# Early staging of the first head pair of attention step 1 in memory shared with the routed expert weights, with those weights loaded later

A Trainium2 kernel in raw Bass, reviewed for correctness before it was run.

## The reference

~~~python
import numpy as np
import jax
import jax.numpy as jnp
def _softmax(x, axis=-1):
    return jax.nn.softmax(x, axis=axis)
def _gelu(x):
    return jax.nn.gelu(x, approximate=True)
def _silu(x):
    return jax.nn.silu(x)
def _sigmoid(x):
    return jax.nn.sigmoid(x)
def _layernorm(x, axis=-1, eps=1e-05):
    m = jnp.mean(x, axis=axis, keepdims=True)
    v = jnp.var(x, axis=axis, keepdims=True)
    return (x - m) / jnp.sqrt(v + eps)
def _scatter_add(tgt, idx, src, axis=0):
    return tgt.at[idx].add(src)
def _segment_sum(src, seg, n):
    return jax.ops.segment_sum(src, seg, n)
kernel_name = 'mk_sandwich_d1_jaxref_r4_061a62'
def setup_inputs(seed: int=0):
    np.random.seed(seed)
    _w = jnp.asarray
    def _L0_attn_setup():
        import math
        import jax, jax.numpy as jnp
        import numpy as np
        def _alibi_slopes(n):
            def pow2_slopes(n):
                start = 2.0 ** (-2.0 ** (-(math.log2(n) - 3)))
                return [start * start ** i for i in range(n)]
            if math.log2(n).is_integer():
                return pow2_slopes(n)
            cp2 = 2 ** math.floor(math.log2(n))
            return pow2_slopes(cp2) + _alibi_slopes(2 * cp2)[0::2][:n - cp2]
        NUM_HEADS = 16
        key = jax.random.key(seed)
        ks = jax.random.split(key, 5)
        B, S, H = (2, 512, 512)
        return {'hidden_states': jax.random.normal(ks[0], (B, S, H), jnp.float32), 'w_qkv': jax.random.normal(ks[1], (H, 3 * H), jnp.float32) * H ** (-0.5), 'b_qkv': jax.random.normal(ks[2], (3 * H,), jnp.float32) * 0.02, 'w_proj': jax.random.normal(ks[3], (H, H), jnp.float32) * H ** (-0.5), 'b_proj': jax.random.normal(ks[4], (H,), jnp.float32) * 0.02}
    _L0_attn_in = _L0_attn_setup()
    def _L0_ffn_setup():
        import jax, jax.numpy as jnp
        import numpy as np
        BS, SLEN, DIM = (2, 512, 512)
        HIDDEN = 352
        E = 8
        TOP_K = 2
        ROUTE_SCALE = 1.0
        def _grouped_swiglu(xr, w1, w2, w3, group_sizes):
            xb = xr.astype(jnp.bfloat16)
            w1t = jnp.swapaxes(w1, 1, 2).astype(jnp.bfloat16)
            w3t = jnp.swapaxes(w3, 1, 2).astype(jnp.bfloat16)
            w2t = jnp.swapaxes(w2, 1, 2).astype(jnp.bfloat16)
            h = jax.nn.silu(jax.lax.ragged_dot(xb, w1t, group_sizes))
            h = h * jax.lax.ragged_dot(xb, w3t, group_sizes)
            return jax.lax.ragged_dot(h, w2t, group_sizes).astype(xr.dtype)
        key = jax.random.key(seed)
        ks = jax.random.split(key, 9)
        s = 0.02
        return {'x': jax.random.normal(ks[0], (BS, SLEN, DIM), jnp.float32), 'gate_w': jax.random.normal(ks[1], (E, DIM), jnp.float32) * s, 'w1': jax.random.normal(ks[2], (E, HIDDEN, DIM), jnp.float32) * s, 'w2': jax.random.normal(ks[3], (E, DIM, HIDDEN), jnp.float32) * s, 'w3': jax.random.normal(ks[4], (E, HIDDEN, DIM), jnp.float32) * s, 'sw1': jax.random.normal(ks[5], (HIDDEN, DIM), jnp.float32) * s, 'sw2': jax.random.normal(ks[6], (DIM, HIDDEN), jnp.float32) * s, 'sw3': jax.random.normal(ks[7], (HIDDEN, DIM), jnp.float32) * s, 'expert_bias': jnp.zeros((E,), jnp.float32)}
    _L0_ffn_in = _L0_ffn_setup()
    _d = {'L0_attn_hidden_states': _L0_attn_in['hidden_states'], 'L0_attn_w_qkv': _L0_attn_in['w_qkv'], 'L0_attn_b_qkv': _L0_attn_in['b_qkv'], 'L0_attn_w_proj': _L0_attn_in['w_proj'], 'L0_attn_b_proj': _L0_attn_in['b_proj'], 'L0_ffn_gate_w': _L0_ffn_in['gate_w'], 'L0_ffn_w1': _L0_ffn_in['w1'], 'L0_ffn_w2': _L0_ffn_in['w2'], 'L0_ffn_w3': _L0_ffn_in['w3'], 'L0_ffn_sw1': _L0_ffn_in['sw1'], 'L0_ffn_sw2': _L0_ffn_in['sw2'], 'L0_ffn_sw3': _L0_ffn_in['sw3'], 'L0_ffn_expert_bias': _L0_ffn_in['expert_bias']}
    _x0 = _d['L0_attn_hidden_states']
    _d['L0_attn_hidden_states'] = jax.random.normal(jax.random.fold_in(jax.random.key(seed), 1), (2, 1024, 512), dtype=_x0.dtype)
    del _x0
    return _d
def reference(L0_attn_hidden_states, L0_attn_w_qkv, L0_attn_b_qkv, L0_attn_w_proj, L0_attn_b_proj, L0_ffn_gate_w, L0_ffn_w1, L0_ffn_w2, L0_ffn_w3, L0_ffn_sw1, L0_ffn_sw2, L0_ffn_sw3, L0_ffn_expert_bias):
    def _L0_attn_ref(hidden_states, w_qkv, b_qkv, w_proj, b_proj):
        import math
        import jax, jax.numpy as jnp
        import numpy as np
        def _alibi_slopes(n):
            def pow2_slopes(n):
                start = 2.0 ** (-2.0 ** (-(math.log2(n) - 3)))
                return [start * start ** i for i in range(n)]
            if math.log2(n).is_integer():
                return pow2_slopes(n)
            cp2 = 2 ** math.floor(math.log2(n))
            return pow2_slopes(cp2) + _alibi_slopes(2 * cp2)[0::2][:n - cp2]
        NUM_HEADS = 16
        B, S, H = hidden_states.shape
        nh = NUM_HEADS
        hd = H // nh
        scale = 1.0 / hd
        qkv = hidden_states @ w_qkv + b_qkv
        q, k, v = jnp.split(qkv, 3, axis=-1)
        q = q.reshape(B, S, nh, hd)
        k = k.reshape(B, S, nh, hd)
        v = v.reshape(B, S, nh, hd)
        scores = jnp.einsum('bqhd,bkhd->bhqk', q, k) * scale
        slopes = jnp.asarray(_alibi_slopes(nh), dtype=scores.dtype)
        pos = jnp.arange(S)
        rel = (pos[None, :] - pos[:, None]).astype(scores.dtype)
        bias = slopes[:, None, None] * rel[None, :, :]
        causal = pos[None, :] <= pos[:, None]
        scores = jnp.where(causal[None, None], scores + bias[None], jnp.finfo(scores.dtype).min)
        attn = jax.nn.softmax(scores, axis=-1)
        out = jnp.einsum('bhqk,bkhd->bqhd', attn, v).reshape(B, S, H)
        return out @ w_proj + b_proj
    def _L0_ffn_ref(x, gate_w, w1, w2, w3, sw1, sw2, sw3, expert_bias):
        import jax, jax.numpy as jnp
        import numpy as np
        BS, SLEN, DIM = (2, 512, 512)
        HIDDEN = 352
        E = 8
        TOP_K = 2
        ROUTE_SCALE = 1.0
        def _grouped_swiglu(xr, w1, w2, w3, group_sizes):
            xb = xr.astype(jnp.bfloat16)
            w1t = jnp.swapaxes(w1, 1, 2).astype(jnp.bfloat16)
            w3t = jnp.swapaxes(w3, 1, 2).astype(jnp.bfloat16)
            w2t = jnp.swapaxes(w2, 1, 2).astype(jnp.bfloat16)
            h = jax.nn.silu(jax.lax.ragged_dot(xb, w1t, group_sizes))
            h = h * jax.lax.ragged_dot(xb, w3t, group_sizes)
            return jax.lax.ragged_dot(h, w2t, group_sizes).astype(xr.dtype)
        bs, slen, dim = x.shape
        xt = x.reshape(bs * slen, dim)
        scores = jax.nn.sigmoid((xt @ gate_w.T).astype(jnp.float32))
        _, sel = jax.lax.top_k(scores + expert_bias[None, :], TOP_K)
        top_scores = jnp.take_along_axis(scores, sel, axis=1) * ROUTE_SCALE
        sel_flat = sel.reshape(-1)
        num_tokens_per_expert = jnp.zeros((E,), jnp.int32).at[sel_flat].add(1)
        order = jnp.argsort(sel_flat, stable=True)
        scores_sorted = top_scores.reshape(-1)[order].astype(x.dtype)
        tok_idx = order // TOP_K
        routed_in = xt[tok_idx] * scores_sorted[:, None]
        routed_out = _grouped_swiglu(routed_in, w1, w2, w3, num_tokens_per_expert)
        shared = jax.nn.silu(xt @ sw1.T) * (xt @ sw3.T) @ sw2.T
        out = shared.at[tok_idx].add(routed_out)
        return out.reshape(bs, slen, dim)
    x = L0_attn_hidden_states
    x = x + _layernorm(_L0_attn_ref(_layernorm(x, axis=-1), L0_attn_w_qkv, L0_attn_b_qkv, L0_attn_w_proj, L0_attn_b_proj), axis=-1)
    x = x + _layernorm(_L0_ffn_ref(_layernorm(x, axis=-1), L0_ffn_gate_w, L0_ffn_w1, L0_ffn_w2, L0_ffn_w3, L0_ffn_sw1, L0_ffn_sw2, L0_ffn_sw3, L0_ffn_expert_bias), axis=-1)
    return x
_drawn_inputs = setup_inputs
def setup_inputs(seed=0):
    import zlib
    import numpy as np
    out = dict(_drawn_inputs(seed))
    spreads = {'L0_ffn_expert_bias': (0.0, 0.1)}
    factors = {}
    for name, (base, spread) in spreads.items():
        noise = np.random.default_rng([zlib.crc32(name.encode()), seed]).standard_normal(out[name].shape)
        drawn = base * np.exp(spread * noise) if base else spread * noise
        out[name] = jnp.asarray(drawn.astype(out[name].dtype))
    for name, factor in factors.items():
        out[name] = (out[name] * factor).astype(out[name].dtype)
    return out
~~~

## The kernel before

This version passed the check below.

Parts that the change does not touch are left out, as marked.

~~~python
import math
from contextlib import ExitStack
import numpy as np
import concourse.bass as bass
from concourse import mybir
F32 = mybir.dt.float32
F32R = mybir.dt.float32r
BF16 = mybir.dt.bfloat16
U32 = mybir.dt.uint32
I32 = mybir.dt.int32
ALU = mybir.AluOpType
ACT = mybir.ActivationFunctionType
AXIS = mybir.AxisListType
P = 128
B, S, D = 2, 1024, 512
HEADS, HD = 16, 32
GROUPS = HEADS // 4
STEPS = B * GROUPS
DC = D // P
CH = 512
HALVES = S // CH
CHUNKS = B * HALVES
TT = CH // P
QT = S // P
HID = 352
MT = 3
MROWS = [128, 128, HID - 256]
E = 8
EPS = 1e-5
MASKED = -1e30
QMID = 256
# ... lines 32 to 34 left out
def listed():
    e, n = np.arange(E), np.arange(8)
    return np.concatenate([e, TS + REGION * e, np.tile(TS * n, E),
# ... lines 38 to 55 left out
class Chain:
    def __init__(self, sem, per_turn):
        self.sem, self.per_turn, self.n, self.base = sem, per_turn, 0, 0
    def turn(self, index):
        assert self.n in (0, self.per_turn), self.n
        self.base, self.n = index * self.per_turn, 0
# ... lines 62 to 72 left out
SCORE_UNITS = [(pair, qc, j) for pair in range(2) for qc in range(2) for j in range(4 * qc + 4)]
MAX_UNITS = [(h, i) for h in range(4) for k in range(QT // 2) for i in (QT - 1 - k, QT // 2 - 1 - k)]
NS, NM = len(SCORE_UNITS), len(MAX_UNITS)
BATCHES = NS // 2
EARLY = 5
SHIFT_AHEAD = 3
MAX_PER_BATCH = [1, 2, 3, 3, 3, 3, 3, 3, 3, 3, 3, 2]
def spread_maxima():
    at = [[] for _ in range(STEPS * BATCHES)]
    for it in range(1, STEPS):
        end = it * BATCHES - SHIFT_AHEAD
        first, u, counts = end - BATCHES, 0, MAX_PER_BATCH
        if it == 1:
            n, u = end, EARLY
            first, counts = 0, [(NM - u + n - 1 - k) // n for k in range(n)]
        for g, count in zip(range(first, end), counts):
            at[g] += [(it, k) for k in range(u, u + count)]
            u += count
        assert u == NM
    return at
MAX_FROM = 12 - NM // DC
def max_in_a(g, d):
    n = (g - MAX_FROM) * DC + d
    return [n] if n >= 0 else []
def max_bank(u):
    return 2 * (u % 2)
def score_bank(v, e):
    return 3 + 2 * (v % 2) + e
VALUE_BANK = 7
INVERT_AT = 5
SHIFT_BANK, SHIFT_COLS = 2, slice(3 * P, 4 * P)
SHIFT_CLEAR = 1
MAX_AT = spread_maxima()
SHIFT_AT = {it * BATCHES - SHIFT_AHEAD: it for it in range(1, STEPS)}
PROJ_AT = [3, 4, 5, 6]
ROOTS_AT = [17, 22]
def group_of(v):
    pair, qc, _ = SCORE_UNITS[v]
    return 2 * pair + qc
GROUP_LAST = [max(v for v in range(NS) if group_of(v) == g) for g in range(4)]
GROUP_END = {v: g for g, v in enumerate(GROUP_LAST)}
TS = 256
TILES = (2 * B * S + E * (TS - 1)) // TS
REGION = TS + B * S
ROWS = E * REGION + TS
PACKED = 8
WORDS = -(-TILES // PACKED)
LISTED = 8 + E + 64 + 64 + TILES + PACKED
PLAN = [("proj", 1, 0), ("tr", 0, 0), ("tr", 0, 1), ("hilo", 0), ("proj", 1, 1), ("gate", 0),
        ("heads", 2), ("norm", 1, 0), ("root", 1, 0), ("hid", 0, 0), ("norm", 1, 1), ("logits", 0),
        ("x1", 1), ("norm", 1, 3), ("norm", 1, 4), ("root", 1, 1), ("route", 0), ("hid", 0, 1),
        ("norm", 1, 5), ("rank", 0), ("pos", 0), ("xs", 0, 0), ("hid", 0, 2), ("proj", 2, 0),
        ("tr", 1, 0), ("tr", 1, 1), ("xs", 0, 1), ("hilo", 1), ("proj", 2, 1), ("gate", 1),
        ("heads", 3), ("norm", 2, 0), ("root", 2, 0), ("hid", 1, 0), ("norm", 2, 1), ("logits", 1),
        ("x1", 2), ("norm", 2, 3), ("norm", 2, 4), ("root", 2, 1), ("route", 1), ("hid", 1, 1),
        ("norm", 2, 5), ("rank", 1), ("pos", 1), ("xs", 1, 0), ("hid", 1, 2), ("proj", 3, 0),
# ... lines 129 to 135 left out
SEATED = [u for u in PLAN if u[0] in ("tr", "proj", "gate", "logits", "hid", "rank", "count")]
ROOTS = [(0, 0), (0, 1)] + [u[1:] for u in PLAN if u[0] == "root"]
SEATS = 4
RING = 4
G_PARTS = ((slice(0, P), slice(0, MT - 1)), (slice(0, MROWS[-1]), slice(MT - 1, MT)))
# ... lines 141 to 144 left out
def used(u):
    return SEATED.index(u) + 1
def freed(u):
    return SEATED.index(u) // SEATS + 1
def root_of(c, n):
    return ROOTS.index((c, n)) + 1
def tail_bank(c, t):
    return 4 * (c % 2) + t
A_CHAIN = 3
NORM_AT = 3
def build(nc, x_in, wqkv, bqk, bv, wp, bp, gate, fold, w1, w3, w2, sw1, sw3, sw2, eb,
          rel, pos, slp_in, ident_in, future_in, lists_in, upper_in, out):
    ctx = ExitStack()
    with ctx:
        def sem(name):
            return ctx.enter_context(nc.semaphore(name))
        def place(stack, name, shape, dt):
            return stack.enter_context(nc.sbuf_tensor(name, shape, dt))
        qk_d = nc.dram_tensor("qk_split", (STEPS, 2, 2, P, S), F32, kind="Internal").ap()
        v_d = nc.dram_tensor("v_rows", (CHUNKS, CH, D), F32, kind="Internal").ap()
        att_d = nc.dram_tensor("attended", (CHUNKS, GROUPS, P, CH), F32, kind="Internal").ap()
        x1_d = nc.dram_tensor("after_attention", (CHUNKS, P, TT, D), F32, kind="Internal").ap()
        xs_d = nc.dram_tensor("rows_by_expert", (ROWS, D), BF16, kind="Internal").ap()
        ro_d = nc.dram_tensor("results_by_tile", (TILES * TS, D), BF16, kind="Internal").ap()
        g_d = nc.dram_tensor("shared_hidden", (CHUNKS - 1, 2, P, MT, CH), F32, kind="Internal").ap()
        rec_d = nc.dram_tensor("one_over_sums", (STEPS, 4, S), F32, kind="Internal").ap()
        w13r = place(ctx, "w13r", [P, E, 2, DC, HID], BF16)
        w2r = place(ctx, "w2r", [P, E, MT, D], BF16)
        ident = place(ctx, "ident", [P, P], F32)
        identb = place(ctx, "identb", [P, P], BF16)
        future = place(ctx, "future", [P, P], BF16)
        upper = place(ctx, "upper", [P, P], BF16)
        ones_b = place(ctx, "ones_b", [P, P], BF16)
        empty = place(ctx, "empty", [P, 1, D], BF16)
        pos_b = place(ctx, "pos_b", [P, 16], F32)
        slp = place(ctx, "slp", [P, GROUPS, 4], F32)
        key_bias = [place(ctx, f"key_bias{n}", [P, 4, 8], F32) for n in range(2)]
        rowmax = place(ctx, "rowmax", [P, 4, QT], F32)
        shift = place(ctx, "shift", [P, 4, QT], F32)
        with ExitStack() as a:
            wraw = place(a, "wraw", [P, 2, DC, D], F32)
            x_a = place(a, "x_a", [P, TT, D], F32)
# ... lines 187 to 219 left out
        with ExitStack() as a:
# ... lines 221 to 283 left out
            ring.append(place(a, f"ring{RING - 1}", [P, D], BF16))
        with ExitStack() as a:
            x1_t = [place(a, f"x1_t{n}", [P, TT, D], F32) for n in range(2)]
            res_t = [place(a, f"res_t{n}", [P, 2, TT, D], BF16) for n in range(2)]
            s2_raw = place(a, "s2_raw", [P, MT, D], F32)
            place(a, "past_lists", [P, 2416], F32)
            with ExitStack() as t:
                xsT = place(t, "xsT", [P, 3, DC, TS], BF16)
                gr = place(t, "gr", [P, 2, MT, TS], BF16)
# ... lines 293 to 300 left out
            gin_lo.append(place(a, f"gin_lo{CHUNKS - 2}", [P, MT, CH], F32R))
        gin_hi.append(g_hi)
        gin_lo.append(g_lo)
        iota_e = lists[:, 0:8].rearrange("p (a b e) -> p a b e", a=1, b=1)
        region_e = lists[:, 8:16].rearrange("p (a b e) -> p a b e", a=1, b=1)
        sizes_j = lists[:, 16:80].rearrange("p (e j) -> p e j", j=8)
        lower_e = lists[:, 80:144].rearrange("p (e f) -> p e f", f=8)
        eights = lists[:, 144 + TILES:144 + TILES + PACKED].rearrange("p (w j) -> p w j", w=1)
        number_s = lists[:, 144:144 + TILES].rearrange("p (s o) -> p s o", o=1)
        ps = ctx.enter_context(nc.psum_tensor("ps", [P, 8, 512], F32))
        wraw_third = [wraw[:, 0, :, :], wraw[:, 1, :, :], wraw_v[:, :, :]]
        ident_loaded = sem("ident_loaded")
        biases_in = sem("biases_in")
        mask_in = sem("mask_in")
        upper_in_place = sem("upper_in_place")
        ones_set = sem("ones_set")
        pads_in = sem("pads_in")
        waited_alone = sem("waited_alone")
        consts_b = sem("consts_b")
        routed_in = sem("routed_in")
        wraw_in = [sem(f"wraw_in{n}") for n in range(3)]
        w_hi_done = sem("w_hi_done")
        w_lo_done = sem("w_lo_done")
# ... lines 324 to 333 left out
        a_ev = sem("a_ev")
        qk_stored = [sem(f"qk_stored{n}") for n in range(4)]
        v_stored = [sem(f"v_stored{n}") for n in range(4)]
        b_tab = sem("b_tab")
        b_init = sem("b_init")
# ... lines 339 to 416 left out
        def wait_alone(eng, sem, value):
            eng.wait_ge(sem, value)
            eng.sem_inc(waited_alone, 1)
        @block.sync
        def _(sp):
            sp.dma_start(ident[:, :], ident_in).then_inc(ident_loaded, 16)
            wq = wqkv.rearrange("(d p) n -> p d n", p=P)
            x_chunks = x_in.rearrange("b (h t p) n -> (b h) p t n", h=HALVES, p=P)
            qk_chunks = qk_d.rearrange("(b g) t l p (h n) -> b h g t p l n", b=B, h=HALVES)
            def store_a(c, last):
                if not last:
                    wait_alone(sp, a_xn, c + 1)
                    sp.dma_start(x_a[:, :, :], x_chunks[c + 1]).then_inc(ax_in, 16)
                for g in range(12):
                    slot = g % 4
                    sp.wait_ge(a_ev, c * 12 + g + 1)
                    if g < 8:
                        sp.dma_start(qk_chunks[c // HALVES, c % HALVES, g % 4, g // 4],
                                     qk_out[:, slot, :, :].bitcast(F32)).then_inc(qk_stored[slot], 16)
                    else:
                        sp.dma_start(v_d[c, slot * P:(slot + 1) * P, :], v_out[:, slot, :]
                                     ).then_inc(v_stored[slot], 16)
            sp.dma_start(x_a[:, :, :], x_chunks[0]).then_inc(ax_in, 16)
            for third in range(3):
                sp.dma_start(wraw_third[third], wq[:, :, third * D:(third + 1) * D]
                             ).then_inc(wraw_in[third], 16)
            sp.dma_start(pos_b[:, :], pos).then_inc(b_tab, 16)
            sp.dma_start(slp[:, :, :], slp_in.rearrange("g p h -> p g h")).then_inc(b_tab, 16)
            sp.dma_start(bqk_a[:, :], bqk).then_inc(biases_in, 16)
            sp.dma_start(bv_a[:, :], bv).then_inc(biases_in, 16)
            v_steps = v_d.rearrange("(b c) (j p) (g d) -> b g p (c j) d", b=B, p=P, d=P)
            def load_values(it, pair):
                cols = slice(64 * pair, 64 * (pair + 1))
                sp.dma_start(v_st[it % 2][:, :, cols], v_steps[it // GROUPS, it % GROUPS, :, :, cols]
                             ).then_inc(b_vin[it % 2], 16)
            def load_pair(it, pair):
                if it >= 2:
                    sp.wait_ge(b_exp, 2 * ((it - 2) * NS + (pair + 1) * NS // 2))
                heads = slice(2 * pair, 2 * pair + 2)
                for t, dst, halves in ((0, q_st[it % 2], (0, 1, 0)), (1, k_st[it % 2], (0, 0, 1))):
                    for r, l in enumerate(halves):
                        sp.dma_start(dst[HD * r:HD * (r + 1), heads, :].bitcast(F32),
                                     qk_d[it, t, l, 64 * pair:64 * (pair + 1), :]
                                     .rearrange("(h d) n -> d h n", d=HD)).then_inc(b_in[it % 2][pair], 16)
                if it >= 2:
                    sp.wait_ge(b_pv, (it - 2) * NS + (pair + 1) * NS // 2)
                if it:
                    load_values(it, pair)
            def store_rows(it):
                rows = q_st[it % 2][:, :, :].bitcast(F32)
                sp.wait_ge(b_shhi, it + 1)
                sp.dma_start(rows[96:97, :, :].rearrange("p h (i n) -> p (h i) n", n=P),
                             shift_hi[:, :].bitcast(F32)).then_inc(b_rows, 16)
                sp.wait_ge(b_shlo, it + 1)
                sp.dma_start(rows[97:98, :, :].rearrange("p h (i n) -> p (h i) n", n=P),
                             shift_lo[:, :].bitcast(F32)).then_inc(b_rows, 16)
            def store_pair(it, pair):
                sp.wait_ge(b_raw, 4 * it + 2 * pair + 2)
                if pair == 0 and it:
                    sp.wait_ge(b_rec, it)
                for e in range(2):
                    row = 64 * pair + HD * e
                    sp.dma_start(sums[row:row + HD, :],
                                 raw[64 + HD * e:65 + HD * e, pair, :, :]
                                 .rearrange("p c (m n) -> p (c m) n", n=HD)).then_inc(sums_in[pair], 16)
                sp.dma_start(att_by_step(it)[64 * pair:64 * (pair + 1)], raw[0:64, pair, :, :]
                             ).then_inc(att_stored[pair], 16)
            def store_recips(it):
                sp.wait_ge(b_rec, it + 1)
                sp.dma_start(rec_d[it].rearrange("h (m n) -> (h m) n", n=HD), recips[:, :]
                             ).then_inc(recs_out, 16)
            def att_by_step(it):
                return att_d.rearrange("(b c) g p n -> b g p c n", c=HALVES)[it // GROUPS, it % GROUPS]
            with sp.Fori(0, CHUNKS - 1) as c:
                store_a(c, False)
            sp.wait_ge(w_lo_done, 3)
            sp.wait_ge(a_xn, CHUNKS)
            sp.wait_ge(a_tr, CHUNKS * DC)
            for s in range(4):
                sp.wait_ge(qk_stored[s], 16 * 2 * HALVES)
                sp.wait_ge(v_stored[s], 16 * HALVES)
            sp.dma_start(rel_b[:, :], rel).then_inc(b_tab, 16)
            load_pair(0, 0)
            load_pair(0, 1)
            store_a(CHUNKS - 1, True)
            store_rows(0)
            sp.wait_ge(a_mm, 12 * CHUNKS)
            load_values(0, 0)
            load_pair(1, 0)
            load_values(0, 1)
            load_pair(1, 1)
            load_pair(2, 0)
            store_pair(0, 0)
            store_rows(1)
            for s in range(4):
                sp.wait_ge(qk_stored[s], 16 * 2 * CHUNKS)
                sp.wait_ge(v_stored[s], 16 * CHUNKS)
            for it in range(1, STEPS - 2):
                load_pair(it + 1, 1)
                store_pair(it - 1, 1)
                store_recips(it - 1)
                load_pair(it + 2, 0)
                store_pair(it, 0)
                store_rows(it + 1)
            load_pair(STEPS - 1, 1)
            store_pair(STEPS - 3, 1)
            store_recips(STEPS - 3)
            out_chunks = out.rearrange("b (h t p) n -> (b h) p t n", h=HALVES, p=P)
            rec_chunks = rec_d.rearrange("(b g) h (c n) -> b c g h n", b=B, c=HALVES)
            def load_rec(c, r):
                for h in range(4):
                    sp.dma_start(rec_c[HD * h:HD * (h + 1), :, :],
                                 rec_chunks[c // HALVES, c % HALVES, 2 * r:2 * r + 2, h, :]
                                 .partition_broadcast(HD)
                                 ).then_inc(c_rec, 16)
            def load_att(c):
# ... lines 533 to 538 left out
            sp.dma_start(wp_c[:, :, :], wp.rearrange("(d p) n -> p d n", p=P)).then_inc(c_wp, 16)
            store_pair(STEPS - 2, 0)
            store_rows(STEPS - 1)
            store_pair(STEPS - 2, 1)
            sp.wait_ge(c_mul, 2)
            load_rec(0, 1)
            store_recips(STEPS - 2)
            sp.wait_ge(b_pv, (STEPS - 1) * NS)
            sp.wait_ge(b_max, STEPS * NM)
            sp.wait_ge(b_rows, 32 * STEPS)
            sp.dma_start(bp_c[:, :], bp).then_inc(c_wp, 16)
            sp.dma_start(x_c[:, :, :], x_chunks[0]).then_inc(c_x, 16)
            sp.dma_start(s13_raw[0][:, :, :], sw1.rearrange("(d p) n -> p d n", p=P)
                         ).then_inc(c_sraw[0], 16)
            sp.dma_start(s13_raw[1][:, :, :], sw3.rearrange("(d p) n -> p d n", p=P)
                         ).then_inc(c_sraw[1], 16)
            def heads_in(n):
                sp.wait_ge(c_proj, n)
                load_att(n)
# ... lines 558 to 641 left out
                    load_x1(c + 2)
            for n in range(2):
                sp.wait_ge(y_stored[n], 16 * 2 * CHUNKS // 2)
        @block.gpsimd
        def _(pool):
            pool.dma_start(future[:, :], future_in).then_inc(mask_in, 16)
            pool.dma_start(upper[:, :], upper_in).then_inc(upper_in_place, 16)
            pool.memset(ones_b[:, :], 1.0).then_inc(ones_set, 1)
            pool.memset(empty[:, :, :], 0.0).then_inc(ones_set, 1)
            pool.wait_ge(wraw_in[2], 16)
            for e in range(E):
                pool.dma_start(w13r[:, e, 0, :, :], w1[e].rearrange("(d p) n -> p d n", p=P)
                               ).then_inc(routed_in, 16)
                pool.dma_start(w13r[:, e, 1, :, :], w3[e].rearrange("(d p) n -> p d n", p=P)
                               ).then_inc(routed_in, 16)
                pool.dma_start(w2r[:, e, :, :], w2[e].rearrange("m p n -> p m n")
                               ).then_inc(routed_in, 16)
            pool.wait_ge(ones_set, 2)
            for e in range(E + 1):
                pool.dma_start(xs_d[REGION * e:REGION * e + TS, :].rearrange("(h p) n -> p h n", p=P),
                               empty[:, :, :].to_broadcast([P, TS // P, D])).then_inc(pads_in, 16)
            pool.wait_ge(b_tab, 48)
            pool.wait_ge(a_xn, CHUNKS)
            def alibi_table(it, h):
                if it or h >= 2:
                    wait_alone(pool, b_max, (it * 4 + h - 1) * QT)
                pool.tensor_scalar(alibi[h % 2][:, :], rel_b[:, :], slp[:, it % GROUPS, h:h + 1], None,
                                   ALU.mult).then_inc(b_alibi, 1)
# ... lines 670 to 676 left out
                                              slp[:, it % GROUPS, h:h + 1], None, ALU.mult)
                last.then_inc(b_kbias, 1)
                for h in range(2, 4):
                    alibi_table(it, h)
            tables(0)
            pool.wait_ge(b_kbias, 1)
            pool.wait_ge(b_alibi, 4)
            pool.memset(k_st[0][96:98, :, :].bitcast(F32), 1.0).then_inc(b_rows_init, 1)
            pool.wait_ge(a_mm, 12 * CHUNKS)
            pool.wait_ge(b_rows_init, 1)
            pool.memset(ones[:, :], 1.0).then_inc(b_init, 1)
            tables(1)
            pool.wait_ge(b_kbias, 2)
            pool.wait_ge(b_alibi, 8)
            pool.memset(k_st[1][96:98, :, :].bitcast(F32), 1.0).then_inc(b_rows_init, 1)
            pool.wait_ge(b_rows_init, 2)
            for it in range(2, STEPS):
                tables(it)
            def normalise_heads(c):
                for g in range(GROUPS):
                    if g == 0:
                        wait_alone(pool, c_att, 16 * (c + 1))
                    if g % 2 == 0:
                        wait_alone(pool, c_rec, 16 * 4 * (2 * c + g // 2 + 1))
                    pool.tensor_tensor(att_c[:, g, :], att_c[:, g, :], rec_c[:, g % 2, :], ALU.mult
                                       ).then_inc(c_mul, 1)
            normalise_heads(0)
            for k in range(2):
# ... lines 705 to 708 left out
            for u in PLAN:
                if u[0] == "heads":
                    normalise_heads(u[1])
                elif u[0] == "xs":
# ... lines 713 to 744 left out
        def _(act):
            def split_w(third):
                act.wait_ge(wraw_in[third], 16)
                act.copy(wqkv_hi[:, :, third * D:(third + 1) * D], wraw_third[third]
                         ).then_inc(w_hi_done, 1)
# ... lines 750 to 765 left out
            def act_a(c, last):
                for g in range(8):
                    act.wait_ge(a_mm, c * 12 + g + 1)
                    if g >= 4:
                        act.wait_ge(qk_stored[g % 4], (c * 2 + 1) * 16)
                    act.activation(qk_out[:, g % 4, 0, :], ps[:, 4 + g % 4, :], ACT.Identity,
                                   bias=bqk_a[:, g:g + 1]).then_inc(a_hi, 1)
                    if g == NORM_AT and not last:
                        root_a(c + 1)
                if not last:
                    high_a(c + 1)
                    for slot in range(4):
                        act.wait_ge(qk_stored[slot], (c + 1) * 32)
            act.wait_ge(biases_in, 32)
            with act.Fori(0, CHUNKS - 1) as c:
                act_a(c, False)
            act_a(CHUNKS - 1, True)
            def exps(it, v):
                pair, qc, j = SCORE_UNITS[v]
                q0 = max(P * j, CH * qc)
                width = CH * (qc + 1) - q0
                if v == 0:
                    act.wait_ge(b_kbias, it + 1)
                for e in range(2):
                    act.wait_ge(b_st, (it * NS + v) * 2 + e + 1)
                    if e == 0 and it * NS + v >= 4:
                        act.wait_ge(b_pv, it * NS + v - 3)
                    act.activation(probs[:, v % 4, e, 0:width], ps[:, score_bank(v, e), 0:width], ACT.Exp,
                                   bias=key_bias[it % 2][:, 2 * pair + e, j - 4 * qc + 4:j - 4 * qc + 5],
                                   scale=1.0 / HD).then_inc(b_exp, 1)
            def shift_rows(it):
                act.wait_ge(b_shT, it + 1)
                if it:
                    act.wait_ge(b_rows, 32 * it)
                act.copy(shift_hi[:, :], ps[0:4 * QT, SHIFT_BANK, SHIFT_COLS]).then_inc(b_shhi, 1)
            def root(n):
                act.wait_ge(c_var, n)
                act.activation(std_c[:, :], var_c[:, :], ACT.Sqrt).then_inc(c_std, 1)
            def copy_out(it, g):
                act.wait_ge(b_pv, it * NS + GROUP_LAST[g] + 1)
                if g % 2 == 0 and it:
                    act.wait_ge(att_stored[g // 2], 16 * it)
                    act.wait_ge(sums_in[g // 2], 32 * it)
                act.copy(raw[:, g // 2, g % 2, :], ps[:, VALUE_BANK, :]).then_inc(b_raw, 1)
            def act_step(it):
                for v in range(NS):
                    if it == STEPS - 1 and v in ROOTS_AT:
                        root(ROOTS_AT.index(v) + 1)
                    exps(it, v)
                    if v == 1 and it:
                        copy_out(it - 1, 3)
                    if v - 2 in GROUP_END:
                        copy_out(it, GROUP_END[v - 2])
                    if v % 2 == 0 and it * BATCHES + v // 2 in SHIFT_AT:
                        shift_rows(SHIFT_AT[it * BATCHES + v // 2])
            shift_rows(0)
            for s in range(4):
                act.wait_ge(qk_stored[s], 16 * 2 * CHUNKS)
                act.wait_ge(v_stored[s], 16 * CHUNKS)
            for it in range(STEPS):
                act_step(it)
# ... lines 827 to 927 left out
        def _(dve):
# ... lines 929 to 979 left out
            def shift_low(it):
                dve.wait_ge(b_shhi, it + 1)
                dve.tensor_tensor(shift_lo[:, :], ps[0:4 * QT, SHIFT_BANK, SHIFT_COLS], shift_hi[:, :],
                                  ALU.subtract).then_inc(b_shlo, 1)
            def product_out(c, g):
                slot = g % 4
# ... lines 986 to 995 left out
            def dve_a(c):
# ... lines 997 to 1001 left out
                for slot in range(4):
                    dve.wait_ge(v_stored[slot], 16 * (c + 1))
            def last_dve_a(c):
                for g in range(12):
# ... lines 1006 to 1021 left out
            def invert_sums(it):
                for pair in range(2):
                    dve.wait_ge(sums_in[pair], 32 * (it + 1))
                if it:
                    dve.wait_ge(recs_out, 16 * it)
# ... lines 1027 to 1050 left out
            def inverted(n):
                dve.wait_ge(c_std, n)
                cc.link(dve, dve.reciprocal(rstd_c[:, :], std_c[:, :]))
            def normed(t, dst, src):
                return dve.tensor_scalar(dst, src, mv_c[:, t, 0:1], rstd_c[:, t:t + 1],
                                         ALU.subtract, ALU.mult)
# ... lines 1057 to 1308 left out
        def _(pe):
            def split_product(dst, terms, start=True, stop=True):
                for n, (lhsT, rhs) in enumerate(terms):
                    last = pe.matmul(dst, lhsT, rhs, start=start and n == 0,
                                     stop=stop and n == len(terms) - 1)
                return last
            def max_scores(it, u):
                h, i = MAX_UNITS[u]
                width = P * (i + 1)
                if u in (0, NM // 2):
                    pe.wait_ge(b_in[it % 2][u // (NM // 2)], 6 * 16 * (it // 2 + 1))
                if u == SHIFT_CLEAR and it:
                    pe.wait_ge(b_shlo, it)
                if it * NM + u >= 2:
                    pe.wait_ge(b_max, it * NM + u - 1)
                for c in range(0, width, 512):
                    w = min(512, width - c)
                    last = pe.matmul(ps[:, max_bank(u) + c // 512, 0:w],
                                     q_st[it % 2][0:96, h, i * P:(i + 1) * P],
                                     k_st[it % 2][0:96, h, c:c + w], start=True, stop=True)
                last.then_inc(b_s1, 1)
            def transposes_a(c):
                pe.wait_ge(a_xn, c + 1)
                for d in range(DC):
                    for t in range(TT):
                        last = pe.transpose(ps[:, d, t * P:(t + 1) * P],
                                            xn_a[:, t, d * P:(d + 1) * P], ident[:, :])
                    last.then_inc(a_tr, 1)
            def pe_a(c, first, last):
                for g in range(12):
                    if g == 8 and not last:
                        transposes_a(c + 1)
                    if g % 4 == 0 and first:
                        pe.wait_ge(w_lo_done, g // 4 + 1)
                    if not (isinstance(c, int) and c == 0 and g < 4):
                        pe.wait_ge(a_ev, c * 12 + g - 3)
                    for d in range(DC):
                        if g == 0:
                            pe.wait_ge(a_xlo, c * DC + d + 1)
                        if g < 8:
                            hi, lo = (w[:, d, g * P:(g + 1) * P] for w in (wqkv_hi, wqkv_lo))
                            terms = [(hi, xT_hi_a[:, d, :]), (hi, xT_lo_a[:, d, :]),
                                     (lo, xT_hi_a[:, d, :])]
                        else:
                            t = g - 8
                            hi, lo = (w[:, d, t * P:(t + 1) * P] for w in (xT_hi_a, xT_lo_a))
# ... lines 1355 to 1358 left out
                        if d == DC - 1:
                            product.then_inc(a_mm, 1)
                        for u in max_in_a(g, d) if last else ():
                            max_scores(0, u)
            pe.wait_ge(ident_loaded, 16)
            transposes_a(0)
            pe_a(0, True, False)
            with pe.Fori(1, CHUNKS - 1) as c:
                pe_a(c, False, False)
            pe_a(CHUNKS - 1, False, True)
            pe.wait_ge(a_ev, 12 * CHUNKS)
            pe.wait_ge(consts_b, 1)
            pe.wait_ge(mask_in, 16)
            def scores_of(it, v):
                pair, qc, j = SCORE_UNITS[v]
                q0 = max(P * j, CH * qc)
                width = CH * (qc + 1) - q0
                for e in range(2):
                    h = 2 * pair + e
                    if it * NS + v >= 2:
                        pe.wait_ge(b_exp, (it * NS + v) * 2 + e - 3)
                    last = pe.matmul(ps[:, score_bank(v, e), 0:width],
                                     k_st[it % 2][0:98, h, j * P:(j + 1) * P],
                                     q_st[it % 2][0:98, h, q0:q0 + width], start=True, stop=P * j != q0)
                    if P * j != q0:
                        last.then_inc(b_st, 1)
                if P * j == q0:
                    for e in range(2):
                        pe.matmul(ps[:, score_bank(v, e), 0:P], identb[:, :], future[:, :],
                                  start=False, stop=True).then_inc(b_st, 1)
            def values_of(it, v):
                pair, qc, j = SCORE_UNITS[v]
                g = group_of(v)
                q0 = max(P * j, CH * qc)
                width = CH * (qc + 1) - q0
                if j == 0 and 4 * it + g:
                    pe.wait_ge(b_raw, 4 * it + g)
                for e in range(2):
                    pe.wait_ge(b_exp, (it * NS + v) * 2 + e + 1)
                    h = 2 * pair + e
                    for row, lhsT in ((HD * e, v_st[it % 2][:, j, HD * h:HD * (h + 1)]),
                                      (64 + HD * e, ones[:, :])):
                        last = pe.matmul(ps[row:row + HD, VALUE_BANK, q0 - CH * qc:CH], lhsT,
                                         probs[:, v % 4, e, 0:width], start=j == 0,
                                         stop=j == 4 * qc + 3, tile_position=(0, row))
                last.then_inc(b_pv, 1)
            def project_first(t):
                if t == 0:
                    pe.wait_ge(c_wp, 32)
                    pe.wait_ge(c_mul, GROUPS)
                    pe.wait_ge(b_max, STEPS * NM)
                    pe.wait_ge(b_shlo, STEPS)
                if t == 3:
                    pe.wait_ge(p_out, 1)
# ... lines 1413 to 1419 left out
            def transpose_shifts(it):
                pe.wait_ge(b_shift, it + 1)
                pe.transpose(ps[0:4 * QT, SHIFT_BANK, SHIFT_COLS], shift[:, :, :].rearrange("p h i -> p (h i)"),
                             ident[:, :]).then_inc(b_shT, 1)
            def pe_batch(g):
                it, b = divmod(g, BATCHES)
                units = MAX_AT[g]
                if it == STEPS - 1 and b in PROJ_AT:
                    project_first(PROJ_AT.index(b))
                for at in units[0:1]:
                    max_scores(*at)
                if b == 0:
                    pe.wait_ge(b_rows, 32 * (it + 1))
                    pe.wait_ge(b_rows_init, min(it + 1, 2))
                scores_of(it, 2 * b)
                for at in units[1:2]:
                    max_scores(*at)
                scores_of(it, 2 * b + 1)
                if g in SHIFT_AT:
                    transpose_shifts(SHIFT_AT[g])
                for at in units[2:]:
                    max_scores(*at)
                if b == 1:
                    pe.wait_ge(b_vin[it % 2], 32 * (it // 2 + 1))
                    pe.wait_ge(b_init, 1)
                if g:
                    of, last = divmod(g - 1, BATCHES)
                    for v in (2 * last, 2 * last + 1):
                        values_of(of, v)
            transpose_shifts(0)
            for u in range(EARLY):
                max_scores(1, u)
            for g in range(STEPS * BATCHES):
                pe_batch(g)
            for v in (NS - 2, NS - 1):
                values_of(STEPS - 1, v)
            pe.wait_ge(b_raw, 4 * STEPS)
            def shared_down(c):
                if c == 0:
                    pe.wait_ge(s2_done, 1)
# ... lines 1460 to 1464 left out
                if c < CHUNKS - 1:
                    pe.wait_ge(g_in[c], 16 * 4)
                else:
                    pe.wait_ge(c_glo, MT * CHUNKS)
                for t in range(TT):
                    tok = slice(t * P, (t + 1) * P)
                    for m in range(MT):
                        r = MROWS[m]
# ... lines 1473 to 1605 left out
def kernel(**inputs):
# ... lines 1607 to 1617 left out
    arrays = {
# ... lines 1619 to 1626 left out
        "fold": np.tile(np.eye(HD, E, dtype=np.float32), (P // HD, 1)),
# ... lines 1628 to 1638 left out
    args = [nc.dram_tensor(f"in_{k}", v.shape, mybir.dt.from_np(v.dtype), kind="ExternalInput").ap()
            for k, v in arrays.items()]
    args.append(nc.dram_tensor("y", (B, S, D), F32, kind="ExternalOutput").ap())
# ... lines 1642 to 1645 left out
~~~

## The change

The change brings forward the query and key loads for heads 0 and 1 of attention step 1, so that the first row-maximum product of that step can run before the shift transpose of step 0. The early data goes into two buffers, `q_first` and `k_first`, that occupy the bytes later given to `w13r`. The expert weights therefore move from the start of the kernel to attention steps 3 to 6, two experts per step. Row-store and row-initialisation semaphore counts are adjusted for the extra transfers.

~~~diff
--- before.py
+++ after.py
@@ -104,12 +104,15 @@
 SHIFT_CLEAR = 1
 MAX_AT = spread_maxima()
 SHIFT_AT = {it * BATCHES - SHIFT_AHEAD: it for it in range(1, STEPS)}
 PROJ_AT = [3, 4, 5, 6]
+WEIGHTS_AT = {3: (0, 1), 4: (2, 3), 5: (4, 5), 6: (6, 7)}
 ROOTS_AT = [17, 22]
 def group_of(v):
     pair, qc, _ = SCORE_UNITS[v]
     return 2 * pair + qc
+def rows_written(steps):
+    return 32 * steps + 32 * (steps >= 2)
 GROUP_LAST = [max(v for v in range(NS) if group_of(v) == g) for g in range(4)]
 GROUP_END = {v: g for g, v in enumerate(GROUP_LAST)}
 TS = 256
 TILES = (2 * B * S + E * (TS - 1)) // TS
@@ -167,8 +170,11 @@
         xs_d = nc.dram_tensor("rows_by_expert", (ROWS, D), BF16, kind="Internal").ap()
         ro_d = nc.dram_tensor("results_by_tile", (TILES * TS, D), BF16, kind="Internal").ap()
         g_d = nc.dram_tensor("shared_hidden", (CHUNKS - 1, 2, P, MT, CH), F32, kind="Internal").ap()
         rec_d = nc.dram_tensor("one_over_sums", (STEPS, 4, S), F32, kind="Internal").ap()
+        with ExitStack() as first:
+            q_first = place(first, "q_first", [P, 2, S], F32R)
+            k_first = place(first, "k_first", [P, 2, S], F32R)
         w13r = place(ctx, "w13r", [P, E, 2, DC, HID], BF16)
         w2r = place(ctx, "w2r", [P, E, MT, D], BF16)
         ident = place(ctx, "ident", [P, P], F32)
         identb = place(ctx, "identb", [P, P], BF16)
@@ -306,8 +312,12 @@
         sizes_j = lists[:, 16:80].rearrange("p (e j) -> p e j", j=8)
         lower_e = lists[:, 80:144].rearrange("p (e f) -> p e f", f=8)
         eights = lists[:, 144 + TILES:144 + TILES + PACKED].rearrange("p (w j) -> p w j", w=1)
         number_s = lists[:, 144:144 + TILES].rearrange("p (s o) -> p s o", o=1)
+        def q_of(it, h):
+            return q_first if it == 1 and h < 2 else q_st[it % 2]
+        def k_of(it, h):
+            return k_first if it == 1 and h < 2 else k_st[it % 2]
         ps = ctx.enter_context(nc.psum_tensor("ps", [P, 8, 512], F32))
         wraw_third = [wraw[:, 0, :, :], wraw[:, 1, :, :], wraw_v[:, :, :]]
         ident_loaded = sem("ident_loaded")
         biases_in = sem("biases_in")
@@ -422,14 +432,16 @@
             sp.dma_start(ident[:, :], ident_in).then_inc(ident_loaded, 16)
             wq = wqkv.rearrange("(d p) n -> p d n", p=P)
             x_chunks = x_in.rearrange("b (h t p) n -> (b h) p t n", h=HALVES, p=P)
             qk_chunks = qk_d.rearrange("(b g) t l p (h n) -> b h g t p l n", b=B, h=HALVES)
-            def store_a(c, last):
+            def store_a(c, last, between=()):
                 if not last:
                     wait_alone(sp, a_xn, c + 1)
                     sp.dma_start(x_a[:, :, :], x_chunks[c + 1]).then_inc(ax_in, 16)
                 for g in range(12):
                     slot = g % 4
+                    if g in between:
+                        load_heads(1, 0, between.index(g))
                     sp.wait_ge(a_ev, c * 12 + g + 1)
                     if g < 8:
                         sp.dma_start(qk_chunks[c // HALVES, c % HALVES, g % 4, g // 4],
                                      qk_out[:, slot, :, :].bitcast(F32)).then_inc(qk_stored[slot], 16)
@@ -448,29 +460,32 @@
             def load_values(it, pair):
                 cols = slice(64 * pair, 64 * (pair + 1))
                 sp.dma_start(v_st[it % 2][:, :, cols], v_steps[it // GROUPS, it % GROUPS, :, :, cols]
                              ).then_inc(b_vin[it % 2], 16)
+            def load_heads(it, pair, n):
+                t, r = divmod(n, 3)
+                l = ((0, 1, 0), (0, 0, 1))[t][r]
+                dst = (q_of, k_of)[t](it, 2 * pair)
+                sp.dma_start(dst[HD * r:HD * (r + 1), 2 * pair:2 * pair + 2, :].bitcast(F32),
+                             qk_d[it, t, l, 64 * pair:64 * (pair + 1), :]
+                             .rearrange("(h d) n -> d h n", d=HD)).then_inc(b_in[it % 2][pair], 16)
             def load_pair(it, pair):
                 if it >= 2:
                     sp.wait_ge(b_exp, 2 * ((it - 2) * NS + (pair + 1) * NS // 2))
-                heads = slice(2 * pair, 2 * pair + 2)
-                for t, dst, halves in ((0, q_st[it % 2], (0, 1, 0)), (1, k_st[it % 2], (0, 0, 1))):
-                    for r, l in enumerate(halves):
-                        sp.dma_start(dst[HD * r:HD * (r + 1), heads, :].bitcast(F32),
-                                     qk_d[it, t, l, 64 * pair:64 * (pair + 1), :]
-                                     .rearrange("(h d) n -> d h n", d=HD)).then_inc(b_in[it % 2][pair], 16)
+                for n in range(6):
+                    load_heads(it, pair, n)
                 if it >= 2:
                     sp.wait_ge(b_pv, (it - 2) * NS + (pair + 1) * NS // 2)
                 if it:
                     load_values(it, pair)
             def store_rows(it):
-                rows = q_st[it % 2][:, :, :].bitcast(F32)
-                sp.wait_ge(b_shhi, it + 1)
-                sp.dma_start(rows[96:97, :, :].rearrange("p h (i n) -> p (h i) n", n=P),
-                             shift_hi[:, :].bitcast(F32)).then_inc(b_rows, 16)
-                sp.wait_ge(b_shlo, it + 1)
-                sp.dma_start(rows[97:98, :, :].rearrange("p h (i n) -> p (h i) n", n=P),
-                             shift_lo[:, :].bitcast(F32)).then_inc(b_rows, 16)
+                parts = ((q_first, 0, 2), (q_st[1], 2, 4)) if it == 1 else ((q_st[it % 2], 0, 4),)
+                for row, held, ready in ((96, shift_hi, b_shhi), (97, shift_lo, b_shlo)):
+                    sp.wait_ge(ready, it + 1)
+                    for dst, first, end in parts:
+                        sp.dma_start(dst[row:row + 1, first:end, :].bitcast(F32)
+                                     .rearrange("p h (i n) -> p (h i) n", n=P),
+                                     held[QT * first:QT * end, :].bitcast(F32)).then_inc(b_rows, 16)
             def store_pair(it, pair):
                 sp.wait_ge(b_raw, 4 * it + 2 * pair + 2)
                 if pair == 0 and it:
                     sp.wait_ge(b_rec, it)
@@ -486,26 +501,27 @@
                 sp.dma_start(rec_d[it].rearrange("h (m n) -> (h m) n", n=HD), recips[:, :]
                              ).then_inc(recs_out, 16)
             def att_by_step(it):
                 return att_d.rearrange("(b c) g p n -> b g p c n", c=HALVES)[it // GROUPS, it % GROUPS]
-            with sp.Fori(0, CHUNKS - 1) as c:
+            with sp.Fori(0, CHUNKS - 2) as c:
                 store_a(c, False)
+            for s in range(4):
+                sp.wait_ge(qk_stored[s], 16 * 2 * HALVES)
+                sp.wait_ge(v_stored[s], 16 * HALVES)
+            store_a(CHUNKS - 2, False, range(3, 9))
             sp.wait_ge(w_lo_done, 3)
             sp.wait_ge(a_xn, CHUNKS)
             sp.wait_ge(a_tr, CHUNKS * DC)
-            for s in range(4):
-                sp.wait_ge(qk_stored[s], 16 * 2 * HALVES)
-                sp.wait_ge(v_stored[s], 16 * HALVES)
             sp.dma_start(rel_b[:, :], rel).then_inc(b_tab, 16)
             load_pair(0, 0)
             load_pair(0, 1)
             store_a(CHUNKS - 1, True)
             store_rows(0)
             sp.wait_ge(a_mm, 12 * CHUNKS)
             load_values(0, 0)
-            load_pair(1, 0)
             load_values(0, 1)
             load_pair(1, 1)
+            load_values(1, 0)
             load_pair(2, 0)
             store_pair(0, 0)
             store_rows(1)
             for s in range(4):
@@ -544,9 +560,9 @@
             load_rec(0, 1)
             store_recips(STEPS - 2)
             sp.wait_ge(b_pv, (STEPS - 1) * NS)
             sp.wait_ge(b_max, STEPS * NM)
-            sp.wait_ge(b_rows, 32 * STEPS)
+            sp.wait_ge(b_rows, rows_written(STEPS))
             sp.dma_start(bp_c[:, :], bp).then_inc(c_wp, 16)
             sp.dma_start(x_c[:, :, :], x_chunks[0]).then_inc(c_x, 16)
             sp.dma_start(s13_raw[0][:, :, :], sw1.rearrange("(d p) n -> p d n", p=P)
                          ).then_inc(c_sraw[0], 16)
@@ -647,17 +663,18 @@
             pool.dma_start(future[:, :], future_in).then_inc(mask_in, 16)
             pool.dma_start(upper[:, :], upper_in).then_inc(upper_in_place, 16)
             pool.memset(ones_b[:, :], 1.0).then_inc(ones_set, 1)
             pool.memset(empty[:, :, :], 0.0).then_inc(ones_set, 1)
-            pool.wait_ge(wraw_in[2], 16)
-            for e in range(E):
+            def routed_weights(e):
                 pool.dma_start(w13r[:, e, 0, :, :], w1[e].rearrange("(d p) n -> p d n", p=P)
                                ).then_inc(routed_in, 16)
                 pool.dma_start(w13r[:, e, 1, :, :], w3[e].rearrange("(d p) n -> p d n", p=P)
                                ).then_inc(routed_in, 16)
                 pool.dma_start(w2r[:, e, :, :], w2[e].rearrange("m p n -> p m n")
                                ).then_inc(routed_in, 16)
+            pool.memset(k_first[96:98, :, :].bitcast(F32), 1.0).then_inc(b_rows_init, 1)
             pool.wait_ge(ones_set, 2)
+            pool.wait_ge(wraw_in[2], 16)
             for e in range(E + 1):
                 pool.dma_start(xs_d[REGION * e:REGION * e + TS, :].rearrange("(h p) n -> p h n", p=P),
                                empty[:, :, :].to_broadcast([P, TS // P, D])).then_inc(pads_in, 16)
             pool.wait_ge(b_tab, 48)
@@ -682,17 +699,20 @@
             pool.wait_ge(b_kbias, 1)
             pool.wait_ge(b_alibi, 4)
             pool.memset(k_st[0][96:98, :, :].bitcast(F32), 1.0).then_inc(b_rows_init, 1)
             pool.wait_ge(a_mm, 12 * CHUNKS)
-            pool.wait_ge(b_rows_init, 1)
+            pool.wait_ge(b_rows_init, 2)
             pool.memset(ones[:, :], 1.0).then_inc(b_init, 1)
             tables(1)
             pool.wait_ge(b_kbias, 2)
             pool.wait_ge(b_alibi, 8)
             pool.memset(k_st[1][96:98, :, :].bitcast(F32), 1.0).then_inc(b_rows_init, 1)
-            pool.wait_ge(b_rows_init, 2)
+            pool.wait_ge(b_rows_init, 3)
             for it in range(2, STEPS):
                 tables(it)
+                if it in WEIGHTS_AT:
+                    for e in WEIGHTS_AT[it]:
+                        routed_weights(e)
             def normalise_heads(c):
                 for g in range(GROUPS):
                     if g == 0:
                         wait_alone(pool, c_att, 16 * (c + 1))
@@ -795,9 +815,9 @@
                                    scale=1.0 / HD).then_inc(b_exp, 1)
             def shift_rows(it):
                 act.wait_ge(b_shT, it + 1)
                 if it:
-                    act.wait_ge(b_rows, 32 * it)
+                    act.wait_ge(b_rows, rows_written(it))
                 act.copy(shift_hi[:, :], ps[0:4 * QT, SHIFT_BANK, SHIFT_COLS]).then_inc(b_shhi, 1)
             def root(n):
                 act.wait_ge(c_var, n)
                 act.activation(std_c[:, :], var_c[:, :], ACT.Sqrt).then_inc(c_std, 1)
@@ -1323,10 +1343,10 @@
                     pe.wait_ge(b_max, it * NM + u - 1)
                 for c in range(0, width, 512):
                     w = min(512, width - c)
                     last = pe.matmul(ps[:, max_bank(u) + c // 512, 0:w],
-                                     q_st[it % 2][0:96, h, i * P:(i + 1) * P],
-                                     k_st[it % 2][0:96, h, c:c + w], start=True, stop=True)
+                                     q_of(it, h)[0:96, h, i * P:(i + 1) * P],
+                                     k_of(it, h)[0:96, h, c:c + w], start=True, stop=True)
                 last.then_inc(b_s1, 1)
             def transposes_a(c):
                 pe.wait_ge(a_xn, c + 1)
                 for d in range(DC):
@@ -1377,10 +1397,10 @@
                     h = 2 * pair + e
                     if it * NS + v >= 2:
                         pe.wait_ge(b_exp, (it * NS + v) * 2 + e - 3)
                     last = pe.matmul(ps[:, score_bank(v, e), 0:width],
-                                     k_st[it % 2][0:98, h, j * P:(j + 1) * P],
-                                     q_st[it % 2][0:98, h, q0:q0 + width], start=True, stop=P * j != q0)
+                                     k_of(it, h)[0:98, h, j * P:(j + 1) * P],
+                                     q_of(it, h)[0:98, h, q0:q0 + width], start=True, stop=P * j != q0)
                     if P * j != q0:
                         last.then_inc(b_st, 1)
                 if P * j == q0:
                     for e in range(2):
@@ -1428,10 +1448,10 @@
                     project_first(PROJ_AT.index(b))
                 for at in units[0:1]:
                     max_scores(*at)
                 if b == 0:
-                    pe.wait_ge(b_rows, 32 * (it + 1))
-                    pe.wait_ge(b_rows_init, min(it + 1, 2))
+                    pe.wait_ge(b_rows, rows_written(it + 1))
+                    pe.wait_ge(b_rows_init, (2, 3)[min(it, 1)])
                 scores_of(it, 2 * b)
                 for at in units[1:2]:
                     max_scores(*at)
                 scores_of(it, 2 * b + 1)
@@ -1445,10 +1465,11 @@
                 if g:
                     of, last = divmod(g - 1, BATCHES)
                     for v in (2 * last, 2 * last + 1):
                         values_of(of, v)
+            max_scores(1, 0)
             transpose_shifts(0)
-            for u in range(EARLY):
+            for u in range(1, EARLY):
                 max_scores(1, u)
             for g in range(STEPS * BATCHES):
                 pe_batch(g)
             for v in (NS - 2, NS - 1):
~~~

## The check

The check is the build for the chip, then a run in the instruction-level simulator with its race detector on. The run must end, and the outputs must be finite and agree with the reference within bounds. The ways it can end:

A. it passes
B. a data race: two accesses to the same memory (SBUF, PSUM or DRAM) that nothing orders, a PSUM bank conflict among them
C. a semaphore race: a wait that different increments can meet, or an increment or clear that is not ordered with a wait and can change what the wait sees
D. deadlock or hang: instructions wait on each other for ever, whether the build finds the cycle, the simulator stops, or the run times out
E. NaN or inf turns up in an output or on the way
F. wrong values: finite, but they differ from the reference by more than the check allows
G. a read of memory that was never written or still holds another tile's data, or an access out of bounds
H. the build refuses the kernel: no space, an operand or instruction that the hardware rules do not allow, or a check of the builder such as low-precision accumulation
I. the chip stops the program with an error

## The review, before the run

**Shared bytes: the riskiest place.** `q_first` and `k_first` take 8 KiB per partition each and are released before `w13r` is placed. One expert of `w13r` takes 2·4·352·2 = 5632 bytes, so the pair lies under experts 0, 1 and 2.
- The first overwrite is `routed_weights(0)`, after `tables(3)`. There `alibi_table(3, 3)` waits for `b_max` at (12+2)·8 = 112, which is unit (3, 15).
- `spread_maxima` starts step 3 at batch 21 with counts 1, 2, 3, …, so unit 15 falls in batch 27. The last reads of the pair are the pair-0 scores of step 1, batches 12 to 17, and its maxima are earlier still.
- PE order, `b_s1`, DVE, `b_max` and the Pool wait form a complete chain. Expert 2 comes one step later.
- The DMA writers are covered: PE has waited on `b_in[1][0]` and `b_rows`, and Pool on `b_rows_init`.

**Early loads.** `load_heads(1, 0, n)` runs in `store_a(CHUNKS - 2, False, range(3, 9))`: six calls, n = 0 to 5.
- It reads `qk_d[1]`, which belongs to batch 0, chunks 0 and 1. The moved waits require 64 on each `qk_stored`, which is two stores per slot over two chunks.
- Only those stores have been issued by then, so the wait cannot be met by others. Chunk 2 writes steps 4 to 7, which are disjoint.
- `Fori(0, CHUNKS - 2)` plus the explicit call still covers chunks 0 to 2. `load_heads` is defined before its first call.

**`b_in` and `b_vin`.** `b_in[1][0]` gets 6·16 = 96, and PE waits for 96 at unit (1, 0). The next increments come from `load_pair(3, 0)`, held by `b_exp`. `b_vin[1]` still gets 32 from `load_values(1, 1)` inside `load_pair(1, 1)` and from the separate `load_values(1, 0)`. All `v_st` loads stay behind `a_mm`.

**`b_rows`.** Step 1 issues four transfers (64) and every other step two (32). `rows_written` gives 32, 96, 128, …, 288, and 7·32+64 = 288. The visible waits in ACT, PE and SP all use it. The waits for `b_shhi` and `b_shlo` make sure that the hi and lo sources are written before the transfers read them. Slices `held[0:16]` and `held[16:32]` match heads 0–1 and 2–3 with `QT` = 8.

**`b_rows_init`.** The increments are `k_first`, `k_st[0]`, `k_st[1]`. Pool waits for 2 before the third, so PE's 2 at step 0 means exactly the first two. From step 1 PE waits for 3.

**PE reordering.** `max_scores(1, 0)` needs `b_max` ≥ 31, so unit 30 has left banks 0 and 1. Its width of 1024 touches only those banks, while the transpose uses bank 2. Unit (1, 1) still waits for `b_shlo`.
- DVE can finish shift 0 from step 0's 32 maxima alone, so no cycle arises.
- DVE could overwrite `rowmax` for (1, 0) without `b_s1` implying that shift 0 is done. Later steps already issue `units[0:1]` before `transpose_shifts` in the same batch, so the unchanged DVE code has to handle that order already.

**Indices and initialisation.** `q_of` and `k_of` select the small buffers only for step 1 with h < 2, inside their second dimension of 2. Rows 0–95 are loaded. Rows 96–97 come from `store_rows(1)` and the `k_first` memset. For step 3, `q_st[1]` heads 0–1 are filled by `load_pair(3, 0)` and `store_rows(3)`, and the `k_st[1]` ones rows cover all heads.

**Build and numerics.** Peak space does not grow, and use of released placements is already the pattern for `wraw` and `x_a`. Operands and arithmetic are unchanged. `routed_in` still receives 24 increments of 16.

**Least trust:** the `w13r` overlap, and any unseen wait that still uses the old `b_rows` multiple.

A 87%, B 5%, C 2%, D 2%, E 0.5%, F 1%, G 1%, H 1%, I 0.5%.

Forecast: A

## The result

The version failed with a data race.

~~~text
RaceCondition: Serialization hazard (Pool instruction with Q7 core 6 writing SBUF partitions 96-111 then Pool instruction with Q7 core 0 writing SBUF partitions 96-111): the earlier instruction is Pool instruction #8 and engine Pool is only synchronized with Pool instructions through #4 when the current instruction issues; two Q7 cores both reading, or both writing, the same 16 SBUF partitions at the same time can corrupt data and hang the Pool engine (seen on trn2 hardware). Make the Pool engine wait for the earlier instruction's completion before it issues the current one.
Earlier instruction:
I-992 :  PL Memset out=[dt.bfloat16@empty_set:[[512, 128], [1, 512]]] mode=Const constant=0  update:S[ones_set]++1
Current instruction:
I-993 :  PL Memset out=[dt.float32@k_first_set+196608:[[2048, 2], [1, 2048]]] mode=Const constant=1065353216  update:S[b_rows_init]++1
~~~

## The repair

A later version passed the same check. Against the failing version:

~~~diff
--- before.py
+++ after.py
@@ -665,20 +665,21 @@
             pool.memset(ones_b[:, :], 1.0).then_inc(ones_set, 1)
             pool.memset(empty[:, :, :], 0.0).then_inc(ones_set, 1)
             def routed_weights(e):
                 pool.dma_start(w13r[:, e, 0, :, :], w1[e].rearrange("(d p) n -> p d n", p=P)
                                ).then_inc(routed_in, 16)
                 pool.dma_start(w13r[:, e, 1, :, :], w3[e].rearrange("(d p) n -> p d n", p=P)
                                ).then_inc(routed_in, 16)
                 pool.dma_start(w2r[:, e, :, :], w2[e].rearrange("m p n -> p m n")
                                ).then_inc(routed_in, 16)
+            pool.wait_ge(ones_set, 2)
             pool.memset(k_first[96:98, :, :].bitcast(F32), 1.0).then_inc(b_rows_init, 1)
-            pool.wait_ge(ones_set, 2)
+            pool.wait_ge(b_rows_init, 1)
             pool.wait_ge(wraw_in[2], 16)
             for e in range(E + 1):
                 pool.dma_start(xs_d[REGION * e:REGION * e + TS, :].rearrange("(h p) n -> p h n", p=P),
                                empty[:, :, :].to_broadcast([P, TS // P, D])).then_inc(pads_in, 16)
             pool.wait_ge(b_tab, 48)
             pool.wait_ge(a_xn, CHUNKS)
             def alibi_table(it, h):
                 if it or h >= 2:
                     wait_alone(pool, b_max, (it * 4 + h - 1) * QT)
~~~

## Why

**The fault.** The change puts a new Pool instruction directly behind two unfinished ones:

- `pool.memset(ones_b[:, :], 1.0).then_inc(ones_set, 1)`
- `pool.memset(empty[:, :, :], 0.0).then_inc(ones_set, 1)`
- `pool.memset(k_first[96:98, :, :].bitcast(F32), 1.0).then_inc(b_rows_init, 1)`
- `pool.wait_ge(ones_set, 2)`

The wait that would prove the first two complete stands one line too late.

No bytes are shared: `empty` and `k_first` are separate buffers. What is shared is a block of 16 SBUF partitions, reached by two different Q7 cores. The memset of `empty` covers 128 partitions, so core 6 writes partitions 96-111.

The memset of `k_first` covers two partitions from 96. The message's access pattern confirms this: a row is 2·1024 = 2048 elements, the offset 196608 is 96·2048, and the partition count is 2. The message gives this work to core 0. The checker therefore evidently counts the share of a core from the instruction's first partition, not by fixed physical partitions.

Core 0 has only its own shares of the earlier Pool instructions in front of the new one; of the `empty` memset that share is partitions 0-15. The Trainium skill's "GPSIMD Engine Reference" says that a core starts the next Pool instruction once its own share is done, while others may still be writing. So core 0 may be writing partitions 96-97 while core 6 still writes `empty` in 96-111. The checker sees Pool synchronised only through its instruction #4, while the `empty` memset is #8, and stops.

The two 128-partition memsets do not conflict with each other, since each core has the same 16 partitions in both.

**The repair.** Moving `pool.wait_ge(ones_set, 2)` above the `k_first` memset removes the reported pair. The two increments of `ones_set` come from the two full-width memsets, so the value 2 means both have completed before the narrow one issues.

The added `pool.wait_ge(b_rows_init, 1)` closes the mirror-image pair. Without it, the narrow memset is followed by the full-width tables, such as `pool.tensor_scalar(alibi[h % 2][:, :], ...)`, where core 6 writes partitions that core 0 wrote last. The printed waits between them in the failing version are on `ones_set`, `wraw_in[2]`, `b_tab` and `a_xn`; none of them is raised by the `k_first` memset. Whether the checker would have reported that pair with only the first wait moved is not run.

Both lines are real waits on completion, so they cure the fault and do not merely quiet the check. The value 1 is safe: `k_first` makes the first increment of `b_rows_init`, and the two `k_st` memsets come later in Pool order.

**What has nothing to do with it.** The repair leaves the overlap of `q_first` and `k_first` with `w13r`, the deferred `routed_weights`, `rows_written`, the early `load_heads` calls and the PE reordering untouched, and the repaired version passed. The place of `pool.wait_ge(wraw_in[2], 16)` does not matter either.

**Not settled.** The evidence does not say which instruction #4 is, or whether the moved wait on `ones_set` alone would have passed.

## On a chip

Probably harmful: the tool message says that two Q7 cores writing the same 16 partitions at once can corrupt data and hang the Pool engine, "seen on trn2 hardware". The skill page "GPSIMD Engine Reference" supports the overlap in time, since consecutive Pool instructions are not a barrier between the cores. No chip run of this kernel is shown.

## The review in hindsight

The review gave B 5% and missed the fault. The step that fell short is "**`b_rows_init`.** The increments are `k_first`, `k_st[0]`, `k_st[1]`. Pool waits for 2 before the third". Its counts are right, and it checked PE as the consumer. Neither it nor any other step asked whether the new memset needs an order against its neighbours on the same engine.

Two things in the code pointed to that question. The diff sets the `k_first` memset before `pool.wait_ge(ones_set, 2)`, directly behind two 128-partition memsets.

The older memsets on the same two partitions are fenced on both sides with Pool's own semaphores. Before `k_st[0][96:98]` stand `pool.wait_ge(b_kbias, 1)` and `pool.wait_ge(b_alibi, 4)`, and after it a wait on `b_rows_init` before the memset of `ones`. `k_st[1]` has the same frame. The new memset on those partitions had neither.

The first place named for least trust, the `w13r` overlap, stayed unchanged in the version that passed.

## What to carry to other kernels

When a Pool instruction starting at a nonzero partition is added or moved, look at every Pool instruction before and after it that no wait on completion separates from it, even if no byte is shared. Ask which Q7 core takes each block of 16 partitions: in this run a two-partition memset from partition 96 fell to core 0, while a full-width one used core 6 there. Waits that frame similar instructions elsewhere in the kernel can be a sign of such a rule.
